# A change to a kernel

A Trainium2 kernel in Tile for eight cores. Each change is traced through the code before it is run; then its result is given, and at the end why.

## The reference

~~~python
import numpy as np
import jax
import jax.numpy as jnp
def _softmax(x, axis=-1):
    return jax.nn.softmax(x, axis=axis)
def _gelu(x):
    return jax.nn.gelu(x, approximate=True)
def _silu(x):
    return jax.nn.silu(x)
def _sigmoid(x):
    return jax.nn.sigmoid(x)
def _layernorm(x, axis=-1, eps=1e-05):
    m = jnp.mean(x, axis=axis, keepdims=True)
    v = jnp.var(x, axis=axis, keepdims=True)
    return (x - m) / jnp.sqrt(v + eps)
def _scatter_add(tgt, idx, src, axis=0):
    return tgt.at[idx].add(src)
def _segment_sum(src, seg, n):
    return jax.ops.segment_sum(src, seg, n)
kernel_name = 'mk_cond_resid_d1_seqx_r2_e96b3f'
def setup_float32(seed: int=0):
    np.random.seed(seed)
    _w = jnp.asarray
    def _rec_inputs():
        import jax
        import jax.numpy as jnp
        _rk = jax.random.key(0)
        x = -0.0003929 + 0.9999 * jax.random.normal(jax.random.fold_in(_rk, 1), (128, 128, 512), jnp.float32)
        _lenS = 128 - jax.random.randint(jax.random.fold_in(_rk, 7), (128,), 0, max(1, 128 // 4) + 1, jnp.int32)
        _lenS2 = 128 - jax.random.randint(jax.random.fold_in(_rk, 8), (128,), 0, max(1, 128 // 4) + 1, jnp.int32)
        cond_2048 = 0.00782532 + 1.00527 * jax.random.normal(jax.random.fold_in(_rk, 11), (128, 1024), jnp.float32)
        return (x, cond_2048)
    x, cond_2048 = _rec_inputs()
    def _L0_cond_setup():
        import jax, jax.numpy as jnp
        import numpy as np
        B, S, D_MODEL, D_INNER, D_STATE = (4, 2048, 512, 1024, 16)
        key = jax.random.key(0)
        ks = jax.random.split(key, 12)
        inp = {'x': jax.random.normal(ks[0], (B, S, D_MODEL), jnp.float32), 't_emb': jax.random.normal(ks[1], (B, D_INNER), jnp.float32), 'W_in': jax.random.normal(ks[2], (2 * D_INNER, D_MODEL), jnp.float32) * 0.02, 'W_conv': jax.random.normal(ks[3], (D_INNER, 1, 4), jnp.float32) * 0.1, 'b_conv': jnp.zeros((D_INNER,), jnp.float32), 'ln_g': jnp.ones((D_INNER,), jnp.float32), 'ln_b': jnp.zeros((D_INNER,), jnp.float32), 'W_xproj': jax.random.normal(ks[4], (3 * D_STATE, D_INNER), jnp.float32) * 0.02, 'W_dt': jax.random.normal(ks[5], (D_STATE, D_STATE), jnp.float32) * 0.01, 'b_dt': jax.random.uniform(ks[6], (D_STATE,), jnp.float32) * 0.1, 'A_log': jax.random.normal(ks[7], (D_STATE,), jnp.float32) * 0.1, 'D': jnp.ones((D_INNER,), jnp.float32) * 0.1, 'W_out': jax.random.normal(ks[8], (D_MODEL, D_INNER), jnp.float32) * 0.02}
        return inp
    _L0_cond_all = _L0_cond_setup()
    _L0_cond_in = {k: v for k, v in _L0_cond_all.items() if k in ('W_in', 'W_conv', 'b_conv', 'ln_g', 'ln_b', 'W_xproj', 'W_dt', 'b_dt', 'A_log', 'D', 'W_out')}
    del _L0_cond_all
    return {'x': x, 'cond_2048': cond_2048, 'L0_cond_W_in': _L0_cond_in['W_in'], 'L0_cond_W_conv': _L0_cond_in['W_conv'], 'L0_cond_b_conv': _L0_cond_in['b_conv'], 'L0_cond_ln_g': _L0_cond_in['ln_g'], 'L0_cond_ln_b': _L0_cond_in['ln_b'], 'L0_cond_W_xproj': _L0_cond_in['W_xproj'], 'L0_cond_W_dt': _L0_cond_in['W_dt'], 'L0_cond_b_dt': _L0_cond_in['b_dt'], 'L0_cond_A_log': _L0_cond_in['A_log'], 'L0_cond_D': _L0_cond_in['D'], 'L0_cond_W_out': _L0_cond_in['W_out']}
def reference_float32(x, cond_2048, L0_cond_W_in, L0_cond_W_conv, L0_cond_b_conv, L0_cond_ln_g, L0_cond_ln_b, L0_cond_W_xproj, L0_cond_W_dt, L0_cond_b_dt, L0_cond_A_log, L0_cond_D, L0_cond_W_out):
    import jax
    import jax.numpy as jnp
    def _L0_cond_ref(x, t_emb, W_in, W_conv, b_conv, ln_g, ln_b, W_xproj, W_dt, b_dt, A_log, D, W_out):
        import jax, jax.numpy as jnp
        import numpy as np
        B, S, D_MODEL, D_INNER, D_STATE = (4, 2048, 512, 1024, 16)
        d_inner = W_conv.shape[0]
        d_state = A_log.shape[0]
        xr, gate = jnp.split(x @ W_in.T, 2, axis=-1)
        xr = xr + t_emb[:, None, :]
        xc = jax.lax.conv_general_dilated(xr.transpose(0, 2, 1), W_conv, (1,), [(3, 0)], feature_group_count=d_inner, dimension_numbers=('NCH', 'OIH', 'NCH')) + b_conv[None, :, None]
        xc = jax.nn.silu(xc).transpose(0, 2, 1)
        mu = xc.mean(-1, keepdims=True)
        var = xc.var(-1, keepdims=True)
        xn = (xc - mu) / jnp.sqrt(var + 1e-05) * ln_g + ln_b
        Bm, Cm, dt = jnp.split(xn @ W_xproj.T, 3, axis=-1)
        dt = jnp.tanh(dt @ W_dt.T + b_dt) * 0.01
        A = -jnp.tanh(A_log)
        Ad = 1.0 + dt * A
        Bd = Bm * jnp.minimum(jnp.linalg.norm(xn, axis=-1, keepdims=True), 1.0)
        h0 = jnp.zeros((xn.shape[0], d_state, d_inner), xn.dtype)
        def step(h, inputs):
            ad, bd, xt, ct = inputs
            h = jnp.clip(h * ad[:, :, None] + bd[:, :, None] * xt[:, None, :], -10.0, 10.0)
            yt = jnp.einsum('bd,bdh->bh', ct, h)
            return (h, yt)
        _, ys = jax.lax.scan(step, h0, (Ad.transpose(1, 0, 2), Bd.transpose(1, 0, 2), xn.transpose(1, 0, 2), Cm.transpose(1, 0, 2)))
        y = ys.transpose(1, 0, 2) + D * xn
        return y * jax.nn.silu(gate) @ W_out.T
    x = x + _L0_cond_ref(x, cond_2048, L0_cond_W_in, L0_cond_W_conv, L0_cond_b_conv, L0_cond_ln_g, L0_cond_ln_b, L0_cond_W_xproj, L0_cond_W_dt, L0_cond_b_dt, L0_cond_A_log, L0_cond_D, L0_cond_W_out)
    return x
_drawn_inputs = setup_float32
def setup_float32(seed=0):
    import zlib
    import numpy as np
    out = dict(_drawn_inputs(seed))
    spreads = {'L0_cond_b_conv': (0.0, 0.1),
     'L0_cond_ln_g': (1.0, 0.2),
     'L0_cond_ln_b': (0.0, 0.1),
     'L0_cond_D': (0.10000000149011612, 0.6)}
    factors = {'L0_cond_W_dt': 34.564, 'L0_cond_b_dt': 27.367, 'L0_cond_A_log': 8.0}
    for name, (base, spread) in spreads.items():
        noise = np.random.default_rng([zlib.crc32(name.encode()), seed]).standard_normal(out[name].shape)
        drawn = base * np.exp(spread * noise) if base else spread * noise
        out[name] = jnp.asarray(drawn.astype(out[name].dtype))
    for name, factor in factors.items():
        out[name] = (out[name] * factor).astype(out[name].dtype)
    return out
def setup_inputs():
    return {k: jnp.asarray(v).astype(jnp.bfloat16) for k, v in setup_float32(0).items()}
def reference(**inputs):
    out = reference_float32(**{k: v.astype(jnp.float32) for k, v in inputs.items()})
    return jax.tree.map(lambda v: v.astype(jnp.bfloat16), out)
~~~

## The kernel

This version passes the check below. Lines that stand in the diff are not repeated here, as marked.

~~~python
from contextlib import ExitStack
import ml_dtypes
import numpy as np
import concourse.bass as bass
from concourse import mybir
from concourse.dve_ops import TENSOR_ADD_SAT
F32 = mybir.dt.float32
F16 = mybir.dt.float16
BF16 = mybir.dt.bfloat16
ACT = mybir.ActivationFunctionType
ALU = mybir.AluOpType
NB = 16
S = 128
DM = 512
DI = 1024
TB = 16
NK = S // TB
PREFIX = "L0_cond_"
def input_shard_spec():
    eight = ("core_a", "core_b", "hbm")
    return {"x": (eight, None, None), "cond_2048": (eight, None)}
def _constants():
    p = np.arange(128)
    j, tq, b = p // 32, (p // 8) % 4, p % 8
    t = tq * 4 + j
    dp = np.zeros((128, 4, 128), np.float16)
    for s in range(4):
        dp[(p + 32 * s) % 128, s, p] = 1
    pi = np.zeros((128, 128), np.float32)
    pi[p, t * 8 + b] = 1
    hot = np.zeros((128, 2, 16, 8), np.float32)
# ... lines 32 to 54 stand in the diff
    with ctx:
        _body(ctx, tc, nc, ins, outs)
def _body(ctx, tc, nc, ins, outs):
    x, cond = ins["x"], ins["cond_2048"]
    W = {k[len(PREFIX):]: v for k, v in ins.items() if k.startswith(PREFIX)}
# ... lines 60 to 108 stand in the diff
    wcr = cst.tile([8, 512], BF16, name="wcr")
    nc.scalar.dma_start(out=wcr[:], in_=W["W_conv"][:, :, :].rearrange("(o p) a q -> o (p a q)", p=128))
    pv = bank(BF16)
    nc.tensor.transpose(pv[:, 0:24], vrow[:], idb[0:24, 0:24])
    wcv = wcr[:].rearrange("o (p q) -> o q p", q=4)
    for q in range(4):
        nc.tensor.transpose(pv[:, 24 + 8 * q:32 + 8 * q], wcv[:, q, :], idb[0:8, 0:8])
    cvec = cst.tile([128, 56], F32, name="cvec")
    nc.vector.tensor_copy(out=cvec[:], in_=pv[:, 0:56])
    lng, lnb, bcv = cvec[:, 0:8], cvec[:, 8:16], cvec[:, 16:24]
    diagw = cst.tile([128, 8, 4, 128], F16, name="diagw")
    dg = cst.tile([128, 8, 128], F16, name="dg")
    for c in range(8):
        for q in range(4):
            nc.vector.tensor_scalar(out=diagw[:, c, q, :], in0=dp[:, 0, :], scalar1=cvec[:, 24 + q * 8 + c:25 + q * 8 + c], scalar2=None, op0=ALU.mult)
# ... lines 124 to 148 stand in the diff
    srp = bank()
    for c in range(8):
        nc.tensor.matmul(srp[:, 0:48], lhsT=ones[:], rhs=wp[:, c, 0:48], start=(c == 0), stop=(c == 7))
    for c in range(8):
        nc.tensor.matmul(srp[:, 64:112], lhsT=bB[:, c, :], rhs=wraw[:, c, :], start=(c == 0), stop=(c == 7))
    srow = cst.tile([128, 2, 48], F32, name="srow")
    nc.vector.tensor_copy(out=srow[:], in_=srp[:, 0:128].rearrange("p (a m) -> p a m", a=2)[:, :, 0:48])
    small = cst.tile([16, 2], BF16, name="small")
# ... lines 157 to 163 stand in the diff
    nc.vector.tensor_scalar(out=bda[:, 1:2], in0=bda[:, 1:2], scalar1=-0.01, scalar2=None, op0=ALU.mult)
    xr = cst.tile([128, 8, 2, 19, 8], F16, name="xr")
    half = cst.tile([128, 2], F32, name="half")
    nc.vector.memset(half[:], 0.5)
    zero16 = cst.tile([128, 16], F32, name="zero16")
    nc.vector.memset(zero16[:], 0.0)
    NW = 2
    WYs, MSs = [], []
    for i in range(NW):
        wy = cst.tile([128, 2, 16, 32], F16, name=f"wy{i}")
        nc.gpsimd.memset(wy[:], 0.0)
        WYs.append(wy)
        ms = cst.tile([128, 2, 128], F16, name=f"ms{i}")
        nc.gpsimd.memset(ms[:], 0.0)
# ... lines 178 to 194 stand in the diff
            nc.gpsimd.memset(xr[:, :, :, 0:3, :].rearrange("p c g t b -> p (c g) (t b)"), 0.0)
# ... lines 196 to 208 stand in the diff
            nc.scalar.copy(out=xr[:, cp * 2:cp * 2 + 2, :, 3:19, :].rearrange("p c g t b -> p (c g) (t b)"),
                           in_=ps[:].rearrange("p (e n) -> p e n", n=128))
            yield
        for cp in range(4):
            ps = bank()
            for a in range(2):
                c = cp * 2 + a
                for g in range(2):
                    for q in range(4):
                        nc.tensor.matmul(ps[:, a * 256 + g * 128:a * 256 + (g + 1) * 128], lhsT=diagw[:, c, q, :],
                                         rhs=xr[:, c, g, q:q + 16, :].rearrange("p (u j) b -> p j u b", j=4), start=(q == 0), stop=(q == 3))
            for a in range(2):
                c = cp * 2 + a
                nc.scalar.activation(xc[:, c, :, 96:224], ps[:, a * 256:(a + 1) * 256].rearrange("p (g n) -> p g n", g=2), ACT.Silu, bias=bcv[:, c:c + 1])
            for a in range(2):
# ... lines 224 to 229 stand in the diff
            for g in range(2):
                for c in range(8):
                    nat = xc[:, c, g, 96:224]
                    nc.tensor.matmul(psv[:, g, 0:128], lhsT=nat, rhs=nat, start=(c == 0 and g == 0), stop=(c == 7), skip_group_check=True)
                    nc.tensor.matmul(psv[:, g, 128:177], lhsT=nat, rhs=wp[:, c, :], start=False, stop=(c == 7), skip_group_check=True)
            pr = wrk.tile([128, 2, 49], F32, name="pr", tag="pr")
            nc.scalar.copy(out=pr[:], in_=psv[:, :, 128:177])
            e2 = wrk.tile([128, 2], F32, name="e2", tag="e2")
# ... lines 238 to 244 stand in the diff
            nc.vector.tensor_scalar(out=sv[:, 0, :], in0=pr[:, :, 48], scalar1=-1.0 / DI, scalar2=None, op0=ALU.mult)
            nc.vector.tensor_tensor(out=sv[:, 3, :], in0=sv[:, 0, :], in1=sv[:, 0, :], op=ALU.mult)
            nc.vector.scalar_tensor_tensor(out=sv[:, 3, :], in0=e2[:], scalar=1.0 / DI, in1=sv[:, 3, :], op0=ALU.mult, op1=ALU.subtract)
# ... lines 248 to 254 stand in the diff
            for gh in range(4):
                nc.tensor.matmul(pm[:, gh * 128:(gh + 1) * 128], lhsT=ms[:, gh // 2, :], rhs=dp[:, (4 - gh) % 4, :], start=True, stop=True)
            msT = wrk.tile([128, 512], F16, name="msT", tag="msT", bufs=1)
# ... lines 258 to 273 stand in the diff
                    nc.tensor.matmul(ps[:, c4 * 128:(c4 + 1) * 128], lhsT=xc[:, c, g, (3 - gh) * 32:(3 - gh) * 32 + 128], rhs=dg[:, c, :], start=(c4 == 0), stop=False, skip_group_check=True)
                nc.tensor.matmul(ps[:], lhsT=msT[:, gh * 128:(gh + 1) * 128], rhs=gb[:, h * 512:(h + 1) * 512], start=False, stop=True, skip_group_check=True)
# ... lines 276 to 282 stand in the diff
            for gh in range(4):
                nc.tensor.matmul(pn[:, gh // 2:gh // 2 + 1], lhsT=dp[:, gh, :], rhs=n2b[:, gh:gh + 1], start=(gh % 2 == 0), stop=(gh % 2 == 1))
            sB = wrk.tile([128, 2], F32, name="sB", tag="sB")
            nc.vector.tensor_copy(out=sB[:], in_=pn[:, 0:2])
            nc.gpsimd.tensor_tensor(out=sB[:], in0=sB[:], in1=half[:], op=ALU.pow)
            nc.vector.scalar_tensor_tensor(out=sB[:], in0=sB[:], scalar=1.0, in1=sv[:, 2, :], op0=ALU.min, op1=ALU.mult)
            t3 = wrk.tile([128, 2, 48], F32, name="t3", tag="t3")
            L = wrk.tile([128, 2, 3, 128], F16, name="L", tag="L")
            for g in range(2):
                nc.vector.scalar_tensor_tensor(out=t3[:, g, :], in0=srow[:, 0, :], scalar=sv[:, 0, g:g + 1], in1=pr[:, g, 0:48], op0=ALU.mult, op1=ALU.add)
                nc.vector.scalar_tensor_tensor(out=t3[:, g, :], in0=srow[:, 1, :], scalar=sv[:, 1, g:g + 1], in1=t3[:, g, :], op0=ALU.mult, op1=ALU.add)
                nc.vector.tensor_scalar(out=t3[:, g, 0:16], in0=t3[:, g, 0:16], scalar1=sB[:, g:g + 1], scalar2=None, op0=ALU.mult)
# ... lines 295 to 308 stand in the diff
            P = st["P"] = wrk.tile([128, 2, 16], F32, name="P", tag="P")
            for g in range(2):
                init = 1.0 if k == 0 else ST[k - 1]["P"][:, g, 15:16]
                nc.vector.tensor_tensor_scan(out=P[:, g, :], data0=av[:, g, :], data1=zero16[:], initial=init, op0=ALU.mult, op1=ALU.add)
            rP = wrk.tile([128, 2, 16], F32, name="rP", tag="rP")
            nc.vector.reciprocal(out=rP[:], in_=P[:])
            hl = st["hl"] = wrk.tile([128, 2, 2, 16], F32, name="hl", tag="hl")
            nc.gpsimd.tensor_scalar(out=hl[:, 0], in0=rP[:], scalar1=10.0, scalar2=1.0, op0=ALU.mult, op1=ALU.mult)
            nc.gpsimd.tensor_scalar(out=hl[:, 1], in0=rP[:], scalar1=-10.0, scalar2=1.0, op0=ALU.mult, op1=ALU.mult)
            BT = wrk.tile([128, 2, 16], F32, name="BT", tag="BT")
            nc.vector.tensor_tensor(out=BT[:], in0=scv[:, :, 0, :], in1=rP[:], op=ALU.mult)
# ... lines 320 to 325 stand in the diff
            for g in range(2):
# ... lines 327 to 337 stand in the diff
            wc = wrk.tile([128, 4, 128], F16, name="wc", tag="wc", bufs=1)
            nc.scalar.copy(out=wc[:].rearrange("p a b -> p (a b)"), in_=pw[:])
# ... lines 340 to 348 stand in the diff
        for gh in range(4):
# ... lines 350 to 355 stand in the diff
            hn = hp.tile([128, DI], F16, name="h", tag="h")
# ... lines 357 to 362 stand in the diff
        st = ST[k]
        st["yb"] = []
        for g in range(2):
            for h in range(2):
                gh = g * 2 + h
                ps = bank()
                nc.tensor.matmul(ps[:], lhsT=dp[:, gh, :], rhs=st["xd"][g][:, h, :], start=True, stop=False, skip_group_check=True)
                for u in range(4):
                    for j in range(4):
                        t = u * 4 + j
                        nc.tensor.matmul(ps[32 * j:32 * j + 32, :], lhsT=st["WY"][:, g, t, :], rhs=st["h"][t][g][:, h * 512:(h + 1) * 512], start=False, stop=(u == 3), skip_group_check=True)
                yb = wrk.tile([128, 512], BF16, name="yb", tag="yb", bufs=5)
# ... lines 375 to 383 stand in the diff
                ps = bank()
# ... lines 385 to 405 stand in the diff
        with tc.collective(replica_groups=[list(range(8))], shared_outs=[ev[:, :, :]], sems=1) as cc:
# ... lines 407 to 438 stand in the diff
~~~

## The check

Each version is built for the chip and then run in the instruction-level simulator with its race detector on. The run must end, and the outputs must be finite and agree with the reference within bounds. A version can fail by a data race, a semaphore race, a deadlock, NaN or inf, wrong values, a read of memory that it has not written, or a refusal by the build. The simulator fills memory that was never written with NaN and refuses most reads of bytes that still belong to an earlier tile. Tile gives a tile its slot at its first write; tiles of one tag take their slots in the order in which the code first writes them, while other ready work may be reordered; a deadlock over slots is found when the kernel is built.

## Change 1, to the kernel above

~~~diff
--- before.py
+++ after.py
@@ -32,23 +32,26 @@
     for g in range(2):
         for bb in range(8):
             hot[g * 8 + bb, g, :, bb] = 1
-    bf = lambda a: a.astype(ml_dtypes.bfloat16)
-    m48 = np.zeros((48, 48), np.float32)
+    m48 = np.zeros((128, 48), np.float32)
     m48[:32, :32] = np.eye(32)
-    rep = np.zeros((16, 128), np.float32)
-    rep[p % 16, p] = 1
-    return {
-        "dp": dp,
-        "pi": bf(pi),
-        "idb": bf(np.eye(128, dtype=np.float32)),
-        "hot": bf(hot.reshape(128, 256)),
-        "mtok": (b[:, None] == np.arange(8)).astype(np.float16),
-        "rt": (t[:, None] == np.arange(16)).astype(np.float16),
-        "mbd": ((p // 16)[:, None] == np.arange(8)).astype(np.float16),
-        "mt4": (tq[:, None] == np.arange(4)).astype(np.float16),
-        "m48": bf(m48),
-        "rep": bf(rep),
-    }
+    rep = np.zeros((128, 128), np.float32)
+    rep[p[:16], :] = (np.arange(128)[None, :] % 16 == np.arange(16)[:, None])
+    half = [
+        ("dp", dp.reshape(128, 512)),
+        ("mtok", b[:, None] == np.arange(8)),
+        ("rt", t[:, None] == np.arange(16)),
+        ("mbd", (p // 16)[:, None] == np.arange(8)),
+        ("mt4", tq[:, None] == np.arange(4)),
+    ]
+    brain = [
+        ("idb", np.eye(128)),
+        ("piT", pi.T),
+        ("pi", pi),
+        ("hot", hot.reshape(128, 256)),
+        ("m48", m48),
+        ("rep", rep),
+    ]
+    return half, brain
 def kernel(tc, ins, outs):
     nc = tc.nc
     ctx = ExitStack()
@@ -60,49 +63,69 @@
     out = outs[0]
     cst = ctx.enter_context(tc.sbuf_pool(name="cst", bufs=1))
     wrk = ctx.enter_context(tc.sbuf_pool(name="wrk", bufs=2))
-    hp = ctx.enter_context(tc.sbuf_pool(name="hp", bufs=37))
+    hp = ctx.enter_context(tc.sbuf_pool(name="hp", bufs=36))
     pu = ctx.enter_context(tc.psum_pool(name="pu", bufs=3))
     pb = ctx.enter_context(tc.psum_pool(name="pb", bufs=2))
     def bank(dtype=F32):
         return pb.tile([128, 512 if dtype == F32 else 1024], dtype, name="bank", tag="bank")
     C = {}
-    for n, a in _constants().items():
-        src = nc.inline_tensor(a, name="c_" + n)
-        dt = BF16 if a.dtype == ml_dtypes.bfloat16 else F16
-        C[n] = cst.tile(list(a.shape), dt, name="k_" + n)
-        nc.scalar.dma_start(out=C[n][:], in_=src[:])
-    dp, idb = C["dp"], C["idb"]
+    for parts, dt, npdt, nm in zip(_constants(), (F16, BF16), (np.float16, ml_dtypes.bfloat16), ("ch", "cb")):
+        arr = np.concatenate([np.asarray(v, np.float32) for _, v in parts], axis=1).astype(npdt)
+        t_ = cst.tile(list(arr.shape), dt, name="k_" + nm)
+        (nc.scalar if nm == "cb" else nc.gpsimd).dma_start(out=t_[:], in_=nc.inline_tensor(arr, name="c_" + nm)[:])
+        o = 0
+        for n, v in parts:
+            C[n] = t_[:, o:o + v.shape[1]]
+            o += v.shape[1]
+    dp = C["dp"].rearrange("p (s n) -> p s n", s=4)
+    idb = C["idb"]
     xs = []
-    xv = x[:, :, :].rearrange("(g b) (k q j) d -> k g j q b d", g=2, k=NK, j=4)
+    xd0 = nc.dram_tensor("xrel0", [2, 128, DM], BF16)
+    xdr = nc.dram_tensor("xrel", [NK - 1, 2, 128, DM], BF16)
+    for g in range(2):
+        (nc.sync, nc.scalar)[g].dma_start(out=xd0[g].rearrange("(t b) d -> b t d", b=8), in_=x[g * 8:g * 8 + 8, 0:TB, :])
+    def relay_x():
+        for g in range(2):
+            for b in range(8):
+                nc.gpsimd.dma_start(out=xdr[:, g, :, :].rearrange("k (t b) d -> b k t d", b=8)[b], in_=x[g * 8 + b, TB:S, :].rearrange("(k t) d -> k t d", t=TB))
     def load_x(k):
-        t_ = wrk.tile([128, 2, DM], BF16, name="x", tag="x", bufs=3)
-        for g in range(2):
-            for j in range(4):
-                for q in range(4):
-                    nc.sync.dma_start(out=t_[32 * j + 8 * q:32 * j + 8 * q + 8, g, :], in_=xv[k, g, j, q])
+        t_ = wrk.tile([128, 2, DM], BF16, name="x", tag="x", bufs=4)
+        nc.sync.dma_start(out=t_[:], in_=(xd0[:, :, :] if k == 0 else xdr[k - 1]).rearrange("g p d -> p g d"))
         xs.append(t_)
     load_x(0)
-    wtmp = ctx.enter_context(tc.sbuf_pool(name="wtmp", bufs=2))
     winT = cst.tile([128, 4, 2 * DI], BF16, name="winT")
     woutT = cst.tile([128, 8, DM], BF16, name="woutT")
-    def load_win(half):
-        for r2 in range(4):
-            wt = wtmp.tile([128, 2, DM], BF16, name="wt", tag="wt")
-            r = half * 8 + r2 * 2
-            nc.sync.dma_start(out=wt[:], in_=W["W_in"][r * 128:(r + 2) * 128, :].rearrange("(a p) d -> p a d", p=128))
-            pt = bank(BF16)
-            for a in range(2):
-                for kd in range(4):
-                    nc.tensor.transpose(pt[:, (kd * 2 + a) * 128:(kd * 2 + a + 1) * 128], wt[:, a, kd * 128:(kd + 1) * 128], idb[:])
-            nc.scalar.copy(out=winT[:, :, r * 128:(r + 2) * 128], in_=pt[:].rearrange("p (k c) -> p k c", k=4))
-    def load_wout():
+    WT = []
+    def fetch_win(r):
+        wt = hp.tile([128, 2, DM], BF16, name="wt", tag="h")
+        nc.sync.dma_start(out=wt[:], in_=W["W_in"][r * 128:(r + 2) * 128, :].rearrange("(a p) d -> p a d", p=128))
+        WT.append((r, wt))
+    for r in range(0, 8, 2):
+        fetch_win(r)
+    def turn_win():
+        r, wt = WT.pop(0)
+        pt = bank(BF16)
+        for a in range(2):
+            for kd in range(4):
+                nc.tensor.transpose(pt[:, (kd * 2 + a) * 128:(kd * 2 + a + 1) * 128], wt[:, a, kd * 128:(kd + 1) * 128], idb)
+        nc.scalar.copy(out=winT[:, :, r * 128:(r + 2) * 128], in_=pt[:].rearrange("p (k c) -> p k c", k=4))
+    def late_weights():
+        for r in range(8, 16, 2):
+            fetch_win(r)
+        wts = []
         for r in range(4):
-            wt = wtmp.tile([128, DI], BF16, name="wt", tag="wt")
+            wt = hp.tile([128, DI], BF16, name="wt", tag="h")
             nc.sync.dma_start(out=wt[:], in_=W["W_out"][r * 128:(r + 1) * 128, :])
+            wts.append(wt)
+        for _ in range(4):
+            turn_win()
+            yield
+        for r in range(4):
             pt = bank(BF16)
             for c in range(8):
-                nc.tensor.transpose(pt[:, c * 128:(c + 1) * 128], wt[:, c * 128:(c + 1) * 128], idb[:])
+                nc.tensor.transpose(pt[:, c * 128:(c + 1) * 128], wts[r][:, c * 128:(c + 1) * 128], idb)
             nc.scalar.copy(out=woutT[:, :, r * 128:(r + 1) * 128], in_=pt[:].rearrange("p (c m) -> p c m", c=8))
+            yield
     vrow = cst.tile([24, 128], BF16, name="vrow")
     for i, n in enumerate(("ln_g", "ln_b", "b_conv")):
         nc.scalar.dma_start(out=vrow[8 * i:8 * i + 8, :], in_=W[n][:].rearrange("(o p) -> o p", p=128))
@@ -124,25 +147,24 @@
         nc.vector.tensor_scalar(out=dg[:, c, :], in0=dp[:, 0, :], scalar1=lng[:, c:c + 1], scalar2=None, op0=ALU.mult)
     te = cst.tile([128, DI], BF16, name="te")
     nc.gpsimd.memset(te[:], 0.0)
-    nc.scalar.dma_start(out=te[0:16, :], in_=cond[:, :])
-    gb = cst.tile([128, DI], BF16, name="gb")
-    nc.gpsimd.memset(gb[:], 0.0)
-    nc.scalar.dma_start(out=gb[0:1, :], in_=W["ln_g"][:].unsqueeze(0))
-    nc.scalar.dma_start(out=gb[1:2, :], in_=W["ln_b"][:].unsqueeze(0))
+    nc.gpsimd.dma_start(out=te[0:16, :], in_=cond[:, :])
+    nc.gpsimd.dma_start(out=te[16:17, :], in_=W["ln_g"][:].unsqueeze(0))
+    nc.gpsimd.dma_start(out=te[17:18, :], in_=W["ln_b"][:].unsqueeze(0))
+    gb = te
     dbc = cst.tile([128, DI], BF16, name="dbc")
-    nc.scalar.dma_start(out=dbc[:], in_=W["D"][:].partition_broadcast(128))
-    wx = wtmp.tile([48, DI], BF16, name="wx", tag="wt")
+    nc.gpsimd.dma_start(out=dbc[:], in_=W["D"][:].partition_broadcast(128))
+    wx = hp.tile([48, DI], BF16, name="wx", tag="h")
     nc.scalar.dma_start(out=wx[:], in_=W["W_xproj"][:, :])
     nc.scalar.dma_start(out=C["m48"][32:48, 32:48], in_=W["W_dt"][:, :].rearrange("a b -> b a"), allow_slow_non_contiguous=True)
     wps = bank()
     for c in range(8):
-        nc.tensor.matmul(wps[:, c * 48:(c + 1) * 48], lhsT=wx[:, c * 128:(c + 1) * 128], rhs=C["m48"][:], start=True, stop=True)
+        nc.tensor.matmul(wps[:, c * 48:(c + 1) * 48], lhsT=wx[:, c * 128:(c + 1) * 128], rhs=C["m48"][0:48, :], start=True, stop=True)
     wraw = cst.tile([128, 8, 48], F16, name="wraw")
     nc.vector.tensor_copy(out=wraw[:], in_=wps[:, 0:384].rearrange("p (c m) -> p c m", c=8))
     wp = cst.tile([128, 8, 49], F16, name="wp")
     nc.vector.memset(wp[:], 1.0)
     nc.vector.tensor_tensor(out=wp[:, :, 0:48], in0=wraw[:], in1=lng.unsqueeze(2).to_broadcast([128, 8, 48]), op=ALU.mult)
-    bB = wtmp.tile([128, 8, 128], F16, name="bB", tag="wt")
+    bB = hp.tile([128, 8, 128], F16, name="bB", tag="h")
     nc.vector.tensor_copy(out=bB[:], in_=lnb.unsqueeze(2).to_broadcast([128, 8, 128]))
     ones = cst.tile([128, 128], F16, name="ones")
     nc.vector.memset(ones[:], 1.0)
@@ -157,7 +179,7 @@
     nc.scalar.dma_start(out=small[:, 0:1], in_=W["b_dt"][:].unsqueeze(1), allow_slow_non_contiguous=True)
     nc.scalar.dma_start(out=small[:, 1:2], in_=W["A_log"][:].unsqueeze(1), allow_slow_non_contiguous=True)
     bap = bank()
-    nc.tensor.matmul(bap[:, 0:2], lhsT=C["rep"][:], rhs=small[:], start=True, stop=True)
+    nc.tensor.matmul(bap[:, 0:2], lhsT=C["rep"][0:16, :], rhs=small[:], start=True, stop=True)
     bda = cst.tile([128, 2], F32, name="bda")
     nc.vector.tensor_copy(out=bda[:, 0:1], in_=bap[:, 0:1])
     nc.scalar.activation(bda[:, 1:2], bap[:, 1:2], ACT.Tanh)
@@ -178,17 +200,18 @@
         MSs.append(ms)
     hzero = hp.tile([128, DI], F16, name="h", tag="h")
     nc.gpsimd.memset(hzero[:], 0.0)
-    load_win(0)
+    for _ in range(4):
+        turn_win()
     ST = {}
-    def phase1(k):
+    def front(k):
         st = ST[k] = {}
         if k + 1 < NK:
             load_x(k + 1)
         pt = bank(BF16)
         for kd in range(4):
             for g in range(2):
-                nc.tensor.transpose(pt[:, (kd * 2 + g) * 128:(kd * 2 + g + 1) * 128], xs[k][:, g, kd * 128:(kd + 1) * 128], idb[:])
-        xT = st["xT"] = wrk.tile([128, 4, 2, 128], BF16, name="xT", tag="xT", bufs=3)
+                nc.tensor.transpose(pt[:, (kd * 2 + g) * 128:(kd * 2 + g + 1) * 128], xs[k][:, g, kd * 128:(kd + 1) * 128], C["piT"])
+        xT = st["xT"] = wrk.tile([128, 4, 2, 128], BF16, name="xT", tag="xT", bufs=4)
         nc.scalar.copy(out=xT[:].rearrange("p a b c -> p (a b c)"), in_=pt[:])
         yield
         if k == 0:
@@ -196,13 +219,13 @@
         else:
             nc.gpsimd.tensor_copy(out=xr[:, :, :, 0:3, :].rearrange("p c g t b -> p (c g) (t b)"),
                                   in_=xr[:, :, :, 16:19, :].rearrange("p c g t b -> p (c g) (t b)"))
-        xc = st["xc"] = wrk.tile([128, 8, 2, 224], F16, name="xc", tag="xc", bufs=1)
+        xc = st["xc"] = wrk.tile([128, 8, 2, 224], F16, name="xc", tag="xc", bufs=2)
         for cp in range(4):
             ps = bank()
             for a in range(2):
                 c = cp * 2 + a
                 o = ps[:, a * 256:(a + 1) * 256]
-                nc.tensor.matmul(o, lhsT=te[:, c * 128:(c + 1) * 128], rhs=C["hot"][:], start=True, stop=False, skip_group_check=True)
+                nc.tensor.matmul(o, lhsT=te[:, c * 128:(c + 1) * 128], rhs=C["hot"], start=True, stop=False, skip_group_check=True)
                 for kd in range(4):
                     for g in range(2):
                         nc.tensor.matmul(o[:, g * 128:(g + 1) * 128], lhsT=winT[:, kd, c * 128:(c + 1) * 128], rhs=xT[:, kd, g, :].rearrange("p (j u b) -> p u j b", u=4, j=4), start=False, stop=(kd == 3), skip_group_check=True)
@@ -224,6 +247,9 @@
                 c = cp * 2 + a
                 nc.gpsimd.tensor_copy(out=xc[:, c, :, 0:96], in_=xc[:, c, :, 128:224])
             yield
+    def back(k):
+        st = ST[k]
+        xc = st["xc"]
         with tc.high_priority():
             ps = bank()
             psv = ps[:].rearrange("p (g n) -> p g n", g=2)
@@ -238,7 +264,6 @@
             for g in range(2):
                 junk = wrk.tile([128, 128], F32, name="junk", tag="junk", bufs=1)
                 nc.vector.tensor_tensor_reduce(out=junk[:], in0=psv[:, g, 0:128], in1=dp[:, 0, :], scale=1.0, scalar=0.0, op0=ALU.mult, op1=ALU.add, accum_out=e2[:, g:g + 1])
-        yield
         with tc.high_priority():
             sv = wrk.tile([128, 4, 2], F32, name="sv", tag="sv")
             ms = MSs[k % NW]
@@ -248,7 +273,7 @@
             nc.vector.tensor_scalar(out=sv[:, 3, :], in0=sv[:, 3, :], scalar1=0.0, scalar2=1e-5, op0=ALU.max, op1=ALU.add)
             nc.gpsimd.tensor_tensor(out=sv[:, 1, :], in0=sv[:, 3, :], in1=half[:], op=ALU.pow)
             nc.vector.reciprocal(out=sv[:, 2, :], in_=sv[:, 1, :])
-            nc.vector.tensor_copy(out=ms[:, :, 0:3], in_=sv[:, 0:3, :].rearrange("p a g -> p g a"))
+            nc.vector.tensor_copy(out=ms[:, :, 16:19], in_=sv[:, 0:3, :].rearrange("p a g -> p g a"))
         yield
         with tc.high_priority():
             pm = bank()
@@ -258,16 +283,16 @@
             nc.scalar.copy(out=msT[:], in_=pm[:])
             pr2 = bank()
             for gh in range(4):
-                nc.tensor.matmul(pr2[:, gh:gh + 1], lhsT=dp[:, (4 - gh) % 4, :], rhs=ms[:, gh // 2, 2:3], start=True, stop=True)
+                nc.tensor.matmul(pr2[:, gh:gh + 1], lhsT=dp[:, (4 - gh) % 4, :], rhs=ms[:, gh // 2, 18:19], start=True, stop=True)
             rs = wrk.tile([128, 4], F32, name="rs", tag="rs")
             nc.scalar.copy(out=rs[:], in_=pr2[:, 0:4])
         yield
-        with tc.high_priority():
-            xn = st["xn"] = [wrk.tile([128, 2, 512], F16, name=f"xn{g}", tag=f"xn{g}", bufs=2) for g in range(2)]
-            xd = st["xd"] = [wrk.tile([128, 2, 512], F16, name=f"xd{g}", tag=f"xd{g}", bufs=2) for g in range(2)]
-            n2 = wrk.tile([128, 4], F32, name="n2", tag="n2")
-            for gh in range(4):
-                g, h = gh // 2, gh % 2
+        yield
+        xn = st["xn"] = [wrk.tile([128, 2, 512], F16, name=f"xn{g}", tag=f"xn{g}", bufs=2) for g in range(2)]
+        n2 = wrk.tile([128, 4], F32, name="n2", tag="n2")
+        for gh in range(4):
+            g, h = gh // 2, gh % 2
+            with tc.high_priority():
                 ps = bank()
                 for c4 in range(4):
                     c = h * 4 + c4
@@ -276,7 +301,10 @@
                 nc.scalar.activation(xn[g][:, h, :], ps[:], ACT.Copy, scale=rs[:, gh:gh + 1])
                 jk = wrk.tile([128, 512], BF16, name="jk", tag="jk", bufs=1)
                 nc.scalar.activation(jk[:], xn[g][:, h, :], ACT.Square, accum_out=n2[:, gh:gh + 1])
-                nc.gpsimd.tensor_tensor(out=xd[g][:, h, :], in0=xn[g][:, h, :], in1=dbc[:, h * 512:(h + 1) * 512], op=ALU.mult)
+            if gh % 2:
+                yield
+        yield
+        with tc.high_priority():
             n2b = wrk.tile([128, 4], BF16, name="n2b", tag="n2b")
             nc.scalar.copy(out=n2b[:], in_=n2[:])
             pn = bank()
@@ -295,14 +323,15 @@
                 nc.vector.tensor_scalar(out=t3[:, g, 16:48], in0=t3[:, g, 16:48], scalar1=sv[:, 2, g:g + 1], scalar2=None, op0=ALU.mult)
                 nc.gpsimd.tensor_tensor(out=L[:, g, :, :].rearrange("p s (b d) -> p s b d", b=8),
                                         in0=t3[:, g, :].rearrange("p (s d) -> p s d", s=3).unsqueeze(2).to_broadcast([128, 3, 8, 16]),
-                                        in1=C["mtok"][:].unsqueeze(1).unsqueeze(3).to_broadcast([128, 3, 8, 16]), op=ALU.mult)
+                                        in1=C["mtok"].unsqueeze(1).unsqueeze(3).to_broadcast([128, 3, 8, 16]), op=ALU.mult)
+        yield
         yield
         with tc.high_priority():
             sc = bank()
             scv = sc[:, 0:96].rearrange("p (g s t) -> p g s t", g=2, s=3)
             for g in range(2):
                 for s_ in range(3):
-                    nc.tensor.matmul(scv[:, g, s_, :], lhsT=L[:, g, s_, :], rhs=C["rt"][:], start=True, stop=True)
+                    nc.tensor.matmul(scv[:, g, s_, :], lhsT=L[:, g, s_, :], rhs=C["rt"], start=True, stop=True)
             av = wrk.tile([128, 2, 16], F32, name="av", tag="av")
             nc.scalar.activation(av[:], scv[:, :, 2, :], ACT.Tanh, bias=bda[:, 0:1])
             nc.vector.tensor_scalar(out=av[:], in0=av[:], scalar1=bda[:, 1:2], scalar2=1.0, op0=ALU.mult, op1=ALU.add)
@@ -320,6 +349,7 @@
             CP = wrk.tile([128, 2, 16], F32, name="CP", tag="CP")
             nc.vector.tensor_tensor(out=CP[:], in0=scv[:, :, 1, :], in1=P[:], op=ALU.mult)
         yield
+        yield
         with tc.high_priority():
             Lt = wrk.tile([128, 2, 224], F16, name="Lt", tag="Lt")
             WY = st["WY"] = WYs[k % NW]
@@ -327,11 +357,11 @@
                 for lo, n, j0 in ((96, 4, 0), (0, 3, 1)):
                     nc.gpsimd.tensor_tensor(out=Lt[:, g, lo:lo + 32 * n].rearrange("p (j u b) -> p j u b", j=n, u=4),
                                             in0=BT[:, g, :].rearrange("p (u j) -> p j u", j=4)[:, j0:j0 + n, :].unsqueeze(3).to_broadcast([128, n, 4, 8]),
-                                            in1=C["mbd"][:].unsqueeze(1).unsqueeze(1).to_broadcast([128, n, 4, 8]), op=ALU.mult)
+                                            in1=C["mbd"].unsqueeze(1).unsqueeze(1).to_broadcast([128, n, 4, 8]), op=ALU.mult)
                 for u in range(4):
                     nc.gpsimd.tensor_tensor(out=WY[:, g, u * 4:u * 4 + 4, u * 8:u * 8 + 8],
                                             in0=CP[:, g, u * 4:u * 4 + 4].unsqueeze(2).to_broadcast([128, 4, 8]),
-                                            in1=C["mbd"][:].unsqueeze(1).to_broadcast([128, 4, 8]), op=ALU.mult)
+                                            in1=C["mbd"].unsqueeze(1).to_broadcast([128, 4, 8]), op=ALU.mult)
             pw = bank()
             for gh in range(4):
                 nc.tensor.matmul(pw[:, gh * 128:(gh + 1) * 128], lhsT=Lt[:, gh // 2, (3 - gh) * 32:(3 - gh) * 32 + 128], rhs=dp[:, 0, :], start=True, stop=True)
@@ -340,9 +370,9 @@
             WU = st["WU"] = wrk.tile([128, 4, 4, 128], F16, name="WU", tag="WU")
             for gh in range(4):
                 nc.gpsimd.tensor_tensor(out=WU[:, gh], in0=wc[:, gh, :].unsqueeze(1).to_broadcast([128, 4, 128]),
-                                        in1=C["mt4"][:].unsqueeze(2).to_broadcast([128, 4, 128]), op=ALU.mult)
-        yield
-    def scan_step(k, t):
+                                        in1=C["mt4"].unsqueeze(2).to_broadcast([128, 4, 128]), op=ALU.mult)
+        yield
+    def burst(k, t):
         st = ST[k]
         j, u = t % 4, t // 4
         us = [pu.tile([128, DI], F32, name="u", tag="u") for _ in range(2)]
@@ -350,6 +380,9 @@
             g, h = gh // 2, gh % 2
             r = 32 * ((j + gh) % 4)
             nc.tensor.matmul(us[g][:, h * 512:(h + 1) * 512], lhsT=st["WU"][r:r + 32, gh, u, :], rhs=st["xn"][g][r:r + 32, h, :], start=True, stop=True)
+        return us
+    def scan_step(k, t, us):
+        st = ST[k]
         hs = []
         for g in range(2):
             prev = hzero if (k == 0 and t == 0) else (st["h"][t - 1][g] if t else ST[k - 1]["h"][15][g])
@@ -357,6 +390,14 @@
             nc.vector.custom_op(TENSOR_ADD_SAT, out=hn[:], in0=prev[:], in1=us[g][:], s0=st["hl"][:, 0, g, t:t + 1], s1=st["hl"][:, 1, g, t:t + 1])
             hs.append(hn)
         st.setdefault("h", []).append(hs)
+    def make_xd(k):
+        st = ST[k]
+        st["xd"] = []
+        for g in range(2):
+            xd = wrk.tile([128, 2, 512], F16, name=f"xd{g}", tag=f"xd{g}", bufs=1)
+            for h in range(2):
+                nc.gpsimd.tensor_tensor(out=xd[:, h, :], in0=st["xn"][g][:, h, :], in1=dbc[:, h * 512:(h + 1) * 512], op=ALU.mult)
+            st["xd"].append(xd)
     evs = [nc.dram_tensor(f"ev{i}", [8, 128, 2 * DM], BF16) for i in range(NK)]
     ov = out[:, :, :].rearrange("(r g b) (k q j) d -> k g j q b r d", r=8, g=2, k=NK, j=4)
     def phase_y(k):
@@ -375,9 +416,9 @@
                 nc.scalar.copy(out=yb[:], in_=ps[:])
                 st["yb"].append(yb)
                 yield
+    ov = out[:, :, :].rearrange("(r g b) (k t) d -> k r g t b d", r=8, g=2, k=NK)
     def phase3(k):
         st = ST[k]
-        ot = wrk.tile([128, 2, DM], BF16, name="ot", tag="ot")
         for g in range(2):
             sg = wrk.tile([128, 2, 512], BF16, name="sg", tag="sg")
             for h in range(2):
@@ -385,21 +426,24 @@
                 for kd in range(4):
                     nc.tensor.matmul(ps[:], lhsT=st["xT"][:, kd, g, :], rhs=winT[:, kd, DI + h * 512:DI + (h + 1) * 512], start=(kd == 0), stop=(kd == 3))
                 nc.scalar.activation(sg[:, h, :], ps[:], ACT.Silu)
-                yield
-            for h in range(2):
                 yb = st["yb"][g * 2 + h]
                 nc.gpsimd.tensor_tensor(out=yb[:], in0=yb[:], in1=sg[:, h, :], op=ALU.mult)
                 yield
+        zTs = []
+        for g in range(2):
             pt = bank(BF16)
             for c in range(8):
-                nc.tensor.transpose(pt[:, c * 128:(c + 1) * 128], st["yb"][g * 2 + c // 4][:, (c % 4) * 128:(c % 4 + 1) * 128], idb[:])
+                nc.tensor.transpose(pt[:, c * 128:(c + 1) * 128], st["yb"][g * 2 + c // 4][:, (c % 4) * 128:(c % 4 + 1) * 128], C["pi"])
             zT = wrk.tile([128, 8, 128], BF16, name="zT", tag="zT")
             nc.scalar.copy(out=zT[:].rearrange("p a b -> p (a b)"), in_=pt[:])
-            yield
+            zTs.append(zT)
+            yield
+        ot = wrk.tile([128, 2, DM], BF16, name="ot", tag="ot")
+        for g in range(2):
             ps = bank()
-            nc.tensor.matmul(ps[:], lhsT=idb[:], rhs=xs[k][:, g, :], start=True, stop=False)
+            nc.tensor.matmul(ps[:], lhsT=idb, rhs=xs[k][:, g, :], start=True, stop=False)
             for c in range(8):
-                nc.tensor.matmul(ps[:], lhsT=zT[:, c, :], rhs=woutT[:, c, :], start=False, stop=(c == 7))
+                nc.tensor.matmul(ps[:], lhsT=zTs[g][:, c, :], rhs=woutT[:, c, :], start=False, stop=(c == 7))
             nc.scalar.copy(out=ot[:, g, :], in_=ps[:])
             yield
         ev = evs[k]
@@ -407,32 +451,39 @@
             (recv,) = cc.sems
             cc.remote_dma_broadcast_einops(ev[:, :, :], ot[:].rearrange("p g d -> p (g d)"), remote_sem=recv, repeat="R p f -> S R p f", strict_dest=False)
             cc.wait_inc(recv, 16, acquire=[ev[:, :, :]])
-        for g in range(2):
-            for j in range(4):
-                for q in range(4):
-                    p0 = 32 * j + 8 * q
-                    nc.sync.dma_start(out=ov[k, g, j, q], in_=ev[:, p0:p0 + 8, g * DM:(g + 1) * DM].rearrange("r b d -> b r d"))
-        yield
-    def drain(gen):
-        for _ in gen:
-            pass
-    drain(phase1(0))
-    load_win(1)
-    load_wout()
-    for k in range(NK):
-        for t in range(TB):
-            scan_step(k, t)
-        if k:
-            drain(phase_y(k - 1))
-        gens = []
-        if k + 1 < NK:
-            gens.append(phase1(k + 1))
-        gens.append(phase3(k - 1)) if k else None
+        for r in range(8):
+            for g in range(2):
+                nc.sync.dma_start(out=ov[k, r, g], in_=ev[r, :, g * DM:(g + 1) * DM].rearrange("(t b) d -> t b d", b=8))
+    def drain(*gens):
+        gens = list(gens)
         while gens:
             for g_ in list(gens):
-                try:
-                    next(g_)
-                except StopIteration:
+                if next(g_, 1) == 1:
                     gens.remove(g_)
-    drain(phase_y(NK - 1))
-    drain(phase3(NK - 1))
+    def chain(*gens):
+        for g_ in gens:
+            yield from g_
+    with tc.manual_schedule(engines={mybir.EngineType.PE}):
+        drain(front(0))
+        drain(back(0), front(1))
+        us = burst(0, 0)
+        for k in range(NK):
+            side = back(k + 1) if k + 1 < NK else iter(())
+            main = chain(late_weights() if k == 0 else chain(phase_y(k - 1), phase3(k - 1)), front(k + 2) if k + 2 < NK else iter(()))
+            n_main = (8 if k == 0 else 12) + (9 if k + 2 < NK else 0)
+            done = 0
+            for t in range(TB):
+                scan_step(k, t, us)
+                if t + 1 < TB:
+                    us = burst(k, t + 1)
+                next(side, None)
+                while done < (t + 1) * n_main / TB:
+                    next(main, None)
+                    done += 1
+                if t == 8:
+                    make_xd(k)
+            drain(side, main)
+            if k + 1 < NK:
+                us = burst(k + 1, 0)
+        drain(phase_y(NK - 1))
+        drain(phase3(NK - 1))
~~~

### Trace

1. Hunks, in order.
 - `_constants`: two lists, each concatenated along columns into one 128-row tile (`k_ch`, `k_cb`). `m48` and `rep` grow to 128 rows, and `piT` is new.
 - Loads: `hp` goes from 37 to 36 slots and `wtmp` is dropped. New DRAM tensors `xd0` [2,128,512] and `xdr` [7,2,128,512] appear. `relay_x` is defined, `load_x` becomes one DMA, and weights stage in tag "h".
 - Setup: `gb = te`, with ln rows at partitions 16 and 17. `wx` and `bB` move to tag "h".
 - `phase1` splits into `front` and `back`. `xc` gets 2 slots, `xT` 4, `x` 4.
 - `ms` columns 0:3 move to 16:19. `xd` moves to `make_xd` with 1 slot.
 - `burst` is split from `scan_step`. `phase3` uses `pi`, and the output stores are regrouped by rank.
 - The main loop is interleaved under `manual_schedule` for PE.

2. Constants. `ch` has 512+8+16+8+4 = 548 columns. `cb` has 128+128+128+256+48+128 = 816. `rep[i, n]` is 1 where n % 16 == i, for i < 16, and its reader takes `C["rep"][0:16, :]`, as `small` has 16 rows. `m48` is read as `[0:48, :]`, against 48 rows of `wx`. The W_dt DMA writes `[32:48, 32:48]` inside that view. These operands match in shape.

3. SBUF, in bytes per partition.
 - `hp`: 36*2048 = 73728 (the `wt`, `wx` and `bB` rows are each 2048).
 - `cst`: 1096+1632+16384+8192+256+1024+224+8192+2048 (dg)+2048 (te)+2048 (dbc)+768+784+256+384+4+8+4864+8+64+4096+1024 = 55404.
 - `wrk`, large tags: x 8192, xT 8192, xc 14336, xn 8192, xd 4096, WU 8192, yb 5120, sg 4096, zT 4096, ot 4096, L 3072. These make 71680. The small tags, with padding, add about 9152, giving 80832.
 - Total: 209964, plus about 116 of padding in `cst`. The Trainium skill gives about 208 KiB usable, which is 212992. About 2.9 KB remains. The net change from the passing version is about -0.8 KB, since `wtmp`, `gb`, one `h` slot and half of `xd` pay for `xc`, `x` and `xT`.

4. Does the new x layout agree with the old one? The old tile put token (q, j, b) at partition 32j+8q+b, with t = 4q+j. The new tile puts it at 8t+b. `pi[p, t*8+b] = 1`, so `piT` has a 1 at row 8t+b, column p. The transpose against `C["piT"]` delivers column p, which restores the old order in `xT`. In `phase3`, `C["pi"]` takes `yb` from order p to order 8t+b, and the residual `idb` with `xs[k]` is already in that order. The store splits `ev` as `"(t b) d -> t b d"` into `ov[k, r, g]`. The order is consistent.

5. Does sharing `te` as `gb` add stray terms? `hot` is nonzero only at rows 0..15, so ln rows 16 and 17 add zero to the cond matmul. `ms` is zero except columns 16:19, so `msT` rows 0..15 are zero against cond. Row 16 (-mean) meets ln_g, row 17 (sqrt) meets ln_b, and row 18 (rstd) meets a memset zero row. `rhs=ms[:, gh // 2, 18:19]` reads rstd. This agrees.

6. Can tag "h" stall?
 - At k=0 the eight late weight tiles sit among the `h` tiles. `n_main` is 8+9 = 17, so after t=7 done = 9 and all eight have been transposed. By then 16 `h` tiles exist, so 16+8 is below 36.
 - At k=1 the 32 tiles of k=0 are live, so t=0 and t=1 take the 4 free slots. `n_main` is 12+9 = 21. After t=0 done = 2, so both g=0 passes of `phase_y(0)` have been issued on PE ahead of `burst(1,2)`. They release 16 tiles for t=2 onward.
 - At k=7 `n_main` is 12: after t=0 done = 1, after t=1 done = 2. The g=0 passes precede `burst(7,3)`, and `scan_step(7,2)` waits on DVE while PE goes on.
 No cycle appears.

7. Other rings.
 - `x` with 4 slots: `front(k+2)` loads x[k+3] over x[k-1] after `phase3(k-1)` in the chain.
 - `xc` with 2 slots: `front(k+2)` replaces xc[k], whose `back(k)` is done.
 - `xn` with 2 slots: `back(k+1)` replaces xn[k-1], whose bursts and `make_xd(k-1)` are traced earlier.
 - `xd` with 1 slot: `make_xd(k)` at t=8 comes after `phase_y(k-1)` has finished.
 - `back(k+1)` writes `WYs[(k+1) % 2]` on about its eleventh resume, after `phase_y(k-1)` has read it.

8. Who writes the DRAM sources of `load_x`? The source is `(xd0[:, :, :] if k == 0 else xdr[k - 1])`. For k=0, the two DMAs on sync and scalar write `xd0[0]` and `xd0[1]`, each a full [128, 512] block: t from 0 to 15 and b from 0 to 7 cover rows 8t+b. That is complete.

9. For k=1 to 7 the source is `xdr[0]` to `xdr[6]`. The only statement writing `xdr` is `nc.gpsimd.dma_start(out=xdr[:, g, :, :]...` inside `def relay_x():`. Is `relay_x()` called? After the definition comes `def load_x(k)`, then `load_x(0)`, then the weight tiles. The setup hunk ends with `for _ in range(4): turn_win()`. `front`, `back`, `late_weights`, `make_xd`, `phase_y`, `phase3` and the main loop contain no call. The unchanged printed lines cannot name it, because the function is new. Every left-out range of the kernel lies inside a printed hunk, so no hidden line can hold a call. The body never runs.

10. Following that on: `drain(front(0))` does `if k + 1 < NK: load_x(k + 1)`, hence `load_x(1)`, which reads `xdr[0]`, that is 2*128*512 elements that nothing has written. The same holds for x[2] to x[7]. These are fresh internal DRAM tensors, filled with NaN when never written. The tile would then go through `front(1)`'s transposes and, as the residual, through `phase3(1)`, so seven of the eight token blocks are lost on every schedule. No missing ordering is involved, because there is no writer at all.

11. Weighing. The operands, slots and space followed above close. The unwritten `xdr` is certain and is met early, at the second x load. Its first form is a read of memory never written. If that read is let through, it appears as NaN in the PE transpose and in the output. The forecast is a failure by the unwritten read, with NaN as the nearest alternative label.

Verdict before the run: it reads memory that it has not written, or goes out of bounds (chance of passing: 3 in 100).

### Result

The version produced NaN or inf.

~~~text
concourse.bass_interp.WorkerFailure: Worker process crashed during simulation: 1 (exit code 1), 2 (exit code 1), 3 (exit code 1), 4 (exit code 1), 5 (exit code 1), 6 (exit code 1), 7 (exit code 1), 8 (exit code 1)
Worker 1 raised bass_rust.NonfiniteError: xrel has 131072 nan elements, 100%
(The other workers' errors are in this exception's `raised`, and on stderr.)
~~~

## Trying a fix

Steps 9 and 10 found this fault: `relay_x` is never called. The message's `xrel` is `xdr`, and its 131072 nan elements, 100%, are one block of 2*128*512. The repair calls the function after the `dbc` load, ahead of every read in `front`.

~~~diff
--- before.py
+++ after.py
@@ -154,4 +154,5 @@
     dbc = cst.tile([128, DI], BF16, name="dbc")
     nc.gpsimd.dma_start(out=dbc[:], in_=W["D"][:].partition_broadcast(128))
+    relay_x()
     wx = hp.tile([48, DI], BF16, name="wx", tag="h")
     nc.scalar.dma_start(out=wx[:], in_=W["W_xproj"][:, :])
~~~

The 16 Pool DMAs fill all seven blocks: each pair (g, b) copies 7*16 rows of 512 to rows 8t+b, the order `load_x` expects, and Tile makes each load wait for them. No SBUF is added. The risk is a second fault further on, in the interleaved schedule, slot rings or layouts, none of which ran past the second x load; the rings and layouts recount well, so a pass is likely. Chance of passing: 85 in 100.

The patched version passed the check.

The run confirms the missing call as the cause, and that the interleaved schedule, slot rings and layouts pass the check; the patched version was not run on a chip. The patch cures the fault, and every hunk of the change stays. It gives up nothing of the change: the relay through `xdr` runs on the Pool queue as written. The printed lines show no other helper left without a call.

## Why change 1 failed

The rule comes from the statement of the check and from the code: bytes must be written before they are read, and a function body that is never called writes none. Before the change `load_x` copied straight from the input `x` through `xv`, so no scratch tensor stood between and no writer could be missing.

On a chip the harm is real (not run): tokens 16 to 127 of `x` would never be read, and whatever the DRAM held would take their place in the outputs.

The trace in hindsight. The forecast of a failure and its cause were right, but its label was not: the verdict named a read of unwritten memory, and the run reported NaN, which step 11 held as the nearest alternative. Steps 9 and 10 decided it, and they hold. Step 11 says the value, if let through, "appears as NaN in the PE transpose and in the output"; the run stopped earlier, at the NaN-filled source. The space sum, 73728 + 55404 + 80832 = 209964, recounts. The version reached the simulation, so the build had found no lack of space and no deadlock over slots, as steps 3, 6 and 7 expected. The layout and values of steps 4 and 5 were not settled by this early stop, but the patched version keeps those lines and passed the check.

To carry over. When a change routes an input through a new scratch tensor filled by a helper function, find the call of that helper for every block that is read, not only its definition.
